# A change to a kernel

A Trainium2 kernel in raw Bass. Each change is traced through the code before it is run; then its result is given, and at the end why.

## The inputs

The reference program's inputs, by name, type and shape:

~~~text
x: float32 [32, 64, 256]
ctx_2048: float32 [32, 64, 256]
mask_BxS2_bf1: bool [32, 64]
L0_attn_wq: float32 [256, 256]
L0_attn_bq: float32 [256]
L0_attn_wk: float32 [256, 256]
L0_attn_bk: float32 [256]
L0_attn_wv: float32 [256, 256]
L0_attn_bv: float32 [256]
L0_attn_wo: float32 [256, 256]
L0_attn_bo: float32 [256]
L0_xattn_Wq: float32 [256, 256]
L0_xattn_Wk: float32 [256, 64]
L0_xattn_Wv: float32 [256, 64]
L0_xattn_Wo: float32 [256, 256]
L0_ffn_gate_w: float32 [8, 256]
L0_ffn_w_gate: float32 [8, 256, 176]
L0_ffn_w_up: float32 [8, 256, 176]
L0_ffn_w_down: float32 [8, 176, 256]
L0_ffn_shgate_w: float32 [256]
L0_ffn_shw_gate: float32 [256, 352]
L0_ffn_shw_up: float32 [256, 352]
L0_ffn_shw_down: float32 [352, 256]
~~~

## The kernel

This version passes the check below. Parts that the changes do not touch are left out, as marked.

~~~python
from contextlib import ExitStack
import numpy as np
import concourse.bass as bass
from concourse import mybir
F32 = mybir.dt.float32
U32 = mybir.dt.uint32
I32 = mybir.dt.int32
U8 = mybir.dt.uint8
BF16 = mybir.dt.bfloat16
F32R = mybir.dt.float32r
ALU = mybir.AluOpType
ACT = mybir.ActivationFunctionType
AX = mybir.AxisListType
P = 128
B, S, D = 32, 64, 256
TILES = B * S // P
# ... lines 17 to 19 left out
SEQS = P // S
HALF = HEADS // 2
NE, H = 8, 176
HC = H // 2
HS = 352
# ... lines 25 to 30 stand in the diff
W_SHGATE = W_DOWN + NE * 2 * D
W_SHUP = W_SHGATE + KC * HS
W_SHDOWN = W_SHUP + KC * HS
# ... lines 34 to 41 left out
BIG = float(np.finfo(np.float32).max)
def wait(eng, sem, count):
    if isinstance(count, int) and count <= 0:
        return
    eng.wait_ge(sem, count)
# ... lines 47 to 50 left out
def attention_iterations(eng, body, last):
    for t in range(-1, STEADY.start):
        body(t, t % 2)
    with eng.Fori(0, len(STEADY) // 2) as pair:
        t = STEADY.start + 2 * pair
# ... lines 56 to 59 left out
def spread(ap, axis, n):
    shape = list(ap.shape)
    shape[axis] = n
    return ap.broadcast_to(shape)
def build(nc, a, out):
    with ExitStack() as ctx:
        def sb(name, shape, dt=F32):
            return ctx.enter_context(nc.sbuf_tensor(name, shape, dt))
        def sem(name):
            return ctx.enter_context(nc.semaphore(name))
        ident = sb("ident", [P, P])
# ... lines 71 to 76 stand in the diff
        ones8 = sb("ones8", [P, NE])
# ... lines 78 to 84 stand in the diff
        st3 = sb("st3", [P, 6])
        mv3 = sb("mv3", [P, 2])
        neg_mean3 = sb("neg_mean3", [P, 1])
# ... lines 88 to 94 stand in the diff
        nmx = sb("nmx", [P, TILES])
        lgs = sb("lgs", [P, TILES, NE])
        pe8 = sb("pe8", [P, TILES, NE])
# ... lines 98 to 106 left out
        w_choice = sb("w_choice", [P, 2, TILES])
# ... lines 108 to 114 left out
        pos = sb("pos", [P, 2, TILES], U32)
        pos_now = sb("pos_now", [P, 2, 2], U32)
# ... lines 117 to 121 left out
        ge = sb("ge", [1, SLOT_TILES, NE])
        slot_e = sb("slot_e", [1, SLOT_TILES])
        slot_ei = sb("slot_ei", [1, SLOT_TILES], I32)
        sgt = sb("sgt", [P, TILES])
        sg4 = sb("sg4", [P, TILES])
        with ExitStack() as attention:
# ... lines 128 to 144 left out
            mask_u8 = sb_attn("mask_u8", [P, TILES, S], U8)
# ... lines 146 to 157 left out
            kv_bd = sb_attn("kv_bd", [P, SEQS, 2, P + HALF])
# ... lines 159 to 170 left out
            v_bd = sb_attn("v_bd", [P, 2, SEQS * GROUPS, 2, DH + 1])
# ... lines 172 to 175 left out
            alibi = sb_attn("alibi", [P, HEADS * S])
            key_off = sb_attn("key_off", [P, TILES, S])
            bias_t = sb_attn("bias_t", [P, HEADS * S])
            sc = sb_attn("sc", [P, HEADS * S])
            pr = sb_attn("pr", [P, HEADS * S])
            prT = sb_attn("prT", [P, 8, P])
            w_stage = sb_attn("w_stage", [P, 2, W_PART])
        s_th = sb("s_th", [P, HS])
        s_gg = sb("s_gg", [P, HS])
# ... lines 185 to 202 stand in the diff
        EX, EG, EH, ED = 0, 2, 4, 6
        names = """x_first x_rest w_self w_cross const_in ctx_in w_ffn consts_v consts_p
# ... lines 205 to 211 left out
            ln3_st ln3_mv neg_mean_ready ln3_ve ln3_rs ln3_nb ln3_done xT_mm xh_ready xl_ready route_mm logits_ready
            routing lgs_ready pe8_ready sgt_ready sg4_ready hotb_ready rank_mm pos_ready pos_now_ready slots_ready sent0 sent1
            s_x_ready s_xT_mm s_xh_ready s_xl_ready s_gate_mm s_up_mm
# ... lines 215 to 221 stand in the diff
        ctx_d = a["ctx"].rearrange("b s d -> (b s) d")
# ... lines 223 to 229 stand in the diff
        @block.sync
        def _(sp):
            sp.dma_start(x_all[:, 0:2, :], x_d[:, 0:2, :]).then_inc(sm["x_first"], 16)
            sp.dma_start(ident[:, :], a["ident"]).then_inc(sm["const_in"], 16)
# ... lines 234 to 236 left out
            sp.dma_start(bq1[:, :], a["bq"]).then_inc(sm["w_self"], 16)
            sp.dma_start(block_mask[:, :], a["block_mask"]).then_inc(sm["const_in"], 16)
# ... lines 239 to 244 stand in the diff
            sp.dma_start(before[:, :], a["before"]).then_inc(sm["const_in"], 16)
            sp.dma_start(wo[:, :, :], a["wo"]).then_inc(sm["w_self"], 16)
# ... lines 247 to 252 left out
            sp.dma_start(alibi[:, :], a["alibi"]).then_inc(sm["const_in"], 16)
            for s in range(SEQS):
                src = bass.AP(a["mask"].tensor, a["mask"].offset + s * S, [[0, S], [SEQS * S, TILES], [1, S]])
                sp.dma_start(mask_u8[s * S:(s + 1) * S, :, :], src).then_inc(sm["const_in"], 16)
            sp.dma_start(x_all[:, 2:TILES, :], x_d[:, 2:TILES, :]).then_inc(sm["x_rest"], 16)
            sp.wait_ge(sm["zeros_ready"], 1)
            sp.dma_start(xs_d.rearrange("(n p) d -> p n d", p=P),
                         spread(zeros[:, :].rearrange("p (o d) -> p o d", o=1), 1, SLOT_TILES)).then_inc(sm["zeroed"], 16)
            def next_ctx(t):
                sp.wait_ge(sm["xcT_mm"], t)
                sp.dma_start(ctx_sb[:, :], ctx_d[bass.ds(t * P, P), :]).then_inc(sm["ctx_in"], 16)
            def next_weights(c, half):
                wait(sp, sm["w_lo_ready"], c - 1)
                sp.dma_start(w_stage[:, half, :], a["w_ffn"][:, bass.ds(c * W_PART, W_PART)]).then_inc(sm[f"w_part{half}"], 16)
# ... lines 267 to 270 left out
            with sp.Fori(0, W_PARTS // 2 - 1) as pair:
                c = 2 + 2 * pair
# ... lines 273 to 275 left out
                next_weights(c + 1, 1)
            for t in range(W_PARTS + 1, TILES):
# ... lines 278 to 311 stand in the diff
            nc.gpsimd.memset(eps[:, :], LN_EPS).then_inc(sm["consts_p"], 1)
            pool.wait_ge(sm["consts_p"], 2)
# ... lines 314 to 324 left out
            def rstd3(t):
                wait(pool, sm["ln3_rs"], t)
                rstd(mv3[:, 1:2], ve3[:, :], rs3[:, bass.ds(t, 1)], sm["ln3_mv"], sm["ln3_ve"], sm["ln3_rs"], t + 1)
                pool.wait_ge(sm["neg_mean_ready"], t + 1)
                pool.wait_ge(sm["ln3_rs"], t + 1)
                nc.gpsimd.tensor_tensor(nb3[:, bass.ds(t, 1)], neg_mean3[:, :], rs3[:, bass.ds(t, 1)], ALU.mult).then_inc(sm["ln3_nb"], 1)
            def add_bo(t):
                pool.wait_ge(sm["ln1_done"], t + 1)
                xt = x_all[:, bass.ds(t, 1), :].rearrange("p t d -> p (t d)")
                nc.gpsimd.tensor_tensor(xt, xt, bo[:, :], ALU.add).then_inc(sm["xbo_ready"], 1)
            def score_bias(t):
                wait(pool, sm["sc_ready"], t)
                ko = spread(key_off[:, bass.ds(t, 1), :], 1, HEADS)
# ... lines 338 to 340 left out
            def subtract_max(t):
                pool.wait_ge(sm["smax_ready"], t + 1)
                v = sc[:, :].rearrange("p (h k) -> p h k", h=HEADS)
                nc.gpsimd.tensor_tensor(v, v, spread(smax[:, :].rearrange("p (h o) -> p h o", o=1), 2, S),
                                        ALU.subtract).then_inc(sm["sub_ready"], 1)
            def split_low(c, half):
                pool.wait_ge(sm["w_hi_ready"], c + 1)
                cols = bass.ds(c * W_PART, W_PART)
# ... lines 349 to 365 left out
            nc.gpsimd.memset(zeros[:, :], 0.0).then_inc(sm["zeros_ready"], 1)
            rstd1(0)
            pool.wait_ge(sm["w_self"], 16 * W_SELF)
# ... lines 369 to 371 left out
            pool.wait_ge(sm["pos_ready"], 1)
            def send(t, p):
# ... lines 374 to 410 stand in the diff
            def transpose_x(t):
                pe.wait_ge(sm["ln1_done"], t + 1)
                for k in range(KC):
                    mm = T.transpose(ps[:, A0, k * P:(k + 1) * P], xn1[:, k * P:(k + 1) * P], ident[:, :])
                mm.then_inc(sm["xn1T_mm"], 1)
            def project_kv(t):
                pe.wait_ge(sm["xn1T_ready"], t + 1)
                for k in range(KC):
                    mm = T.matmul(ps[:, A2, :], xn1T[:, k, :], wkv[:, k, :], start=(k == 0), stop=(k == KC - 1))
                mm.then_inc(sm["kv_mm"], 1)
            def project_q(t):
                for c in range(KC):
                    for k in range(KC):
                        mm = T.matmul(ps[:, A0, (KC + c) * P:(KC + c + 1) * P], wq[:, k, c * P:(c + 1) * P], xn1T[:, k, :],
                                      start=(k == 0), stop=(k == KC - 1))
                mm.then_inc(sm["q_mm"], 1)
            def key_value(t):
# ... lines 428 to 430 left out
                alone(pe, sm["pe_passed"])
                for s in range(SEQS):
                    rows = slice(s * S, (s + 1) * S)
                    for c in range(2):
                        for j in range(4):
                            g = c * 4 + j
                            mm = T.matmul(ps[32 * j:32 * j + 32, (A2, A1)[s], c * 33:c * 33 + 33],
                                          kf[rows, g * 32:g * 32 + 32], vo[rows, g, :], start=True, stop=True)
                mm.then_inc(sm["kvs_mm"], 1)
            def query_kv(t):
                pe.wait_ge(sm["kvs_ready"], t + 1)
                pe.wait_ge(sm["qf_ready"], t + 1)
                for c in range(2):
                    for s in range(SEQS):
                        mm = T.matmul(ps[s * S:(s + 1) * S, A1, c * (P + HALF):(c + 1) * (P + HALF)],
                                      qf[:, c, s * S:(s + 1) * S], kv_bd[:, s, c, :], start=True, stop=True)
                mm.then_inc(sm["numden_mm"], 1)
            def transpose_o(t):
                pe.wait_ge(sm["o_ready"], t + 1)
                for k in range(KC):
                    mm = T.transpose(ps[:, A1, k * P:(k + 1) * P], o[:, k * P:(k + 1) * P], ident[:, :])
                mm.then_inc(sm["oT_mm"], 1)
            def project_attn(t):
                pe.wait_ge(sm["oT_ready"], t + 1)
                for k in range(KC):
                    mm = T.matmul(ps[:, A1, 0:D], oT[:, k, :], wo[:, k, :], start=(k == 0), stop=(k == KC - 1))
                mm.then_inc(sm["attn_mm"], 1)
            def transpose_xc(t):
                pe.wait_ge(sm["ctx_in"], 16 * (t + 1))
                pe.wait_ge(sm["q1_ready"], 2 * (t + 2 if has(t, 1) else t + 1))
                for k in range(KC):
                    T.transpose(ps[:, A0, (KC + k) * P:(KC + k + 1) * P], ctx_sb[:, k * P:(k + 1) * P], ident[:, :])
                pe.wait_ge(sm["ln2_done"], t + 1)
                for k in range(KC):
                    mm = T.transpose(ps[:, A0, k * P:(k + 1) * P], xn2[:, k * P:(k + 1) * P], ident[:, :])
# ... lines 466 to 481 left out
            def project_q2(t):
                wait(pe, sm["xl_ready"], t - 2)
                for c in range(KC):
                    for k in range(KC):
                        mm = T.matmul(ps[:, B3, c * P:(c + 1) * P], xwq[:, k, c * P:(c + 1) * P], xcT[:, k, :],
                                      start=(k == 0), stop=(k == KC - 1))
                mm.then_inc(sm["q2_mm"], 1)
            def scores(t, c):
                if c == 0:
# ... lines 491 to 495 left out
                    alone(pe, sm["pe_passed"])
                for j in range(4):
                    q = slice(32 * j, 32 * j + 32)
                    for s in range(SEQS):
                        mm = T.matmul(ps[s * S:(s + 1) * S, B0 + j, c * P:(c + 1) * P],
                                      q2T[q, c, s * S:(s + 1) * S], k_bd[q, c, :, s * S:(s + 1) * S],
# ... lines 502 to 504 left out
            def transpose_probs(t):
                pe.wait_ge(sm["exp_ready"], t + 1)
                for b in range(8):
                    mm = T.transpose(ps[:, B0 + b // 4, (b % 4) * P:(b % 4 + 1) * P], pr[:, b * P:(b + 1) * P],
                                     ident[:, :])
                mm.then_inc(sm["prT_mm"], 1)
            def probs_values(t, q):
                pe.wait_ge(sm["prT_ready"], 2 * (t + 1))
                wait(pe, sm["x2_ready"], t)
                alone(pe, sm["pe_passed"])
                for c in range(2):
                    for j in range(4):
                        for s in range(SEQS):
                            col = (c * 4 + j) * 2 * (DH + 1)
                            mm = T.matmul(ps[s * S:(s + 1) * S, A3, col:col + 2 * (DH + 1)],
                                          prT[:, 2 * j + c, s * S:(s + 1) * S],
# ... lines 521 to 523 left out
            def transpose_o2(t):
                pe.wait_ge(sm["o2_ready"], t + 1)
                for k in range(KC):
                    mm = T.transpose(ps[:, A3, k * P:(k + 1) * P], o2[:, k * P:(k + 1) * P], ident[:, :])
                mm.then_inc(sm["o2T_mm"], 1)
            def project_cross(t):
                pe.wait_ge(sm["o2T_ready"], t + 1)
                for k in range(KC):
                    mm = T.matmul(ps[:, A3, 0:D], o2T[:, k, :], xwo[:, k, :], start=(k == 0), stop=(k == KC - 1))
                mm.then_inc(sm["xo_mm"], 1)
            def product(out_ap, hi, lo, rows, cols, first, last):
                for lhs, rhs, st, en in ((hi, w_hi, first, False), (hi, w_lo, False, False), (lo, w_hi, False, last)):
                    mm = T.matmul(out_ap, lhs, rhs[rows, cols], start=st, stop=en)
                return mm
            def transpose_x3(t):
# ... lines 539 to 545 stand in the diff
                pe.wait_ge(sm["vbd_ready"], min(t + 4, TILES) if isinstance(t, int) else t + 4)
                for k in range(KC):
                    mm = product(ps[:, B2, 0:ROUTE], xh[:, 0, k, :], xl[:, 0, k, :], slice(0, P),
# ... lines 549 to 587 left out
            pe.wait_ge(sm["const_in"], 16 * W_CONST)
            pe.wait_ge(sm["w_self"], 16 * W_SELF)
            pe.wait_ge(sm["w_cross"], 16 * W_CROSS)
# ... lines 591 to 595 left out
            def ranks():
                pe.wait_ge(sm["hotb_ready"], 1)
                for r in range(2):
                    T.matmul(ps[:, LG, 0:NE * TILES], before_b[:, :], hot_b[:, r, :], start=(r == 0), stop=(r == 1))
                for r in range(2):
                    mm = T.matmul(ps[:, LG, NE * TILES:2 * NE * TILES], ones_b[:, :], hot_b[:, r, :], start=(r == 0), stop=(r == 1))
                mm.then_inc(sm["rank_mm"], 1)
            def transpose_sx(t, p):
# ... lines 604 to 610 stand in the diff
                wait(pe, sm["s_h_ready"], t - 1)
                for bank, base, done in ((GT, W_SHGATE, "s_gate_mm"), (UP, W_SHUP, "s_up_mm")):
                    for k in range(KC):
# ... lines 614 to 616 left out
            def transpose_sh(t, p):
                pe.wait_ge(sm["s_h_ready"], t + 1)
                wait(pe, sm["s_hl_ready"], t)
                T.transpose(ps[:, HT, 0:P], s_h[:, p, 0:P], ident[:, :])
                T.transpose(ps[:, HT, P:2 * P], s_h[:, p, P:2 * P], ident[:, :])
                T.transpose(ps[0:HS_LAST, HT, 2 * P:3 * P], s_h[:, p, 2 * P:HS], ident[:, :]).then_inc(sm["hT_mm"], 1)
# ... lines 623 to 630 left out
            def shared(t, p, prev, prev2, nxt):
# ... lines 632 to 634 left out
                if prev:
# ... lines 636 to 642 left out
            with pe.Fori(1, TILES // 2 - 1) as pair:
                t = 2 * pair
# ... lines 645 to 653 left out
            def transpose_slots(i, q):
                p = q % 2
                pe.wait_ge(sm[f"xs_in{q}"], 4 * (i - q) + 16)
                wait(pe, sm["e_xl_ready"], i - 1)
                for k in range(KC):
                    mm = T.transpose(ps[:, EX + p, k * P:(k + 1) * P], xs[:, q, k * P:(k + 1) * P], ident[:, :])
                mm.then_inc(sm["e_xT_mm"], 1)
            def gate_up(i, p, e):
                pe.wait_ge(sm["e_xl_ready"], i + 1)
                wait(pe, sm["e_h_ready"], i - 1)
                for k in range(KC):
                    mm = product(ps[:, EG + p, 0:2 * H], xh[:, p, k, :], xl[:, p, k, :], slice(0, P),
                                 bass.ds(e * (KC * 2 * H) + (W_GU + k * 2 * H), 2 * H), k == 0, k == KC - 1)
# ... lines 667 to 673 left out
            def expert_down(i, p, e):
                pe.wait_ge(sm["e_hl_ready"], i + 1)
                wait(pe, sm["e_y_ready"], i - 1)
# ... lines 677 to 679 left out
                mm.then_inc(sm["e_down_mm"], 1)
# ... lines 681 to 685 left out
            for i in range(SLOT_TILES + 2):
                p = i % 2
                if i < SLOT_TILES:
                    expert[i] = expert_of(i)
                    gate_up(i, p, expert[i])
                if 1 <= i <= SLOT_TILES:
                    transpose_h(i - 1, 1 - p)
                if i + 2 < SLOT_TILES:
# ... lines 694 to 697 left out
        def _(act):
            A = nc.scalar
            def k_exp(t):
                act.wait_ge(sm["k1_ready"], t + 1)
                wait(act, sm["kf_ready"], t)
                A.activation(ke[:, :], k1[:, :], ACT.Exp, bias=minus_one[:, :]).then_inc(sm["ke_ready"], 1)
            def q_exp(t):
                act.wait_ge(sm["q_mm"], t + 1)
                wait(act, sm["qf_ready"], t)
                for c in range(KC):
                    A.activation(q1[:, c, :], ps[:, A0, (KC + c) * P:(KC + c + 1) * P], ACT.Identity,
                                 bias=bq1[:, c:c + 1]).then_inc(sm["q1_ready"], 1)
                act.wait_ge(sm["q1_ready"], 2 * (t + 1))
                A.activation(qe[:, :, :], q1[:, :, :], ACT.Exp, bias=minus_one[:, :]).then_inc(sm["qe_ready"], 1)
            def copy_xcT(t):
                act.wait_ge(sm["xcT_mm"], t + 1)
                wait(act, sm["q2_mm"], t)
                A.activation(xcT[:, :, :].rearrange("p c t -> p (c t)"), ps[:, A0, :], ACT.Copy).then_inc(sm["xcT_ready"], 1)
            def copy_prT(t):
                act.wait_ge(sm["prT_mm"], t + 1)
                wait(act, sm["pv_mm"], t)
                for b in range(2):
                    A.activation(prT[:, 4 * b:4 * b + 4, :].rearrange("p c t -> p (c t)"), ps[:, B0 + b, :],
                                 ACT.Copy).then_inc(sm["prT_ready"], 1)
            def scale_q2(t):
                act.wait_ge(sm["q2_mm"], t + 1)
                wait(act, sm["scores_mm"], t)
                A.activation(q2T[:, :, :].rearrange("p c t -> p (c t)"), ps[:, B3, 0:D], ACT.Copy,
                             scale=DH ** -0.5).then_inc(sm["q2T_ready"], 1)
            def copy_oT(t):
                act.wait_ge(sm["oT_mm"], t + 1)
                wait(act, sm["attn_mm"], t)
                A.activation(oT[:, :, :].rearrange("p c t -> p (c t)"), ps[:, A1, 0:D], ACT.Copy).then_inc(sm["oT_ready"], 1)
            def copy_o2T(t):
                act.wait_ge(sm["o2T_mm"], t + 1)
                wait(act, sm["xo_mm"], t)
                A.activation(o2T[:, :, :].rearrange("p c t -> p (c t)"), ps[:, A3, 0:D], ACT.Copy).then_inc(sm["o2T_ready"], 1)
            def copy_xn1T(t):
                act.wait_ge(sm["xn1T_mm"], t + 1)
                wait(act, sm["q_mm"], t)
                A.activation(xn1T[:, :, :].rearrange("p c t -> p (c t)"), ps[:, A0, 0:D], ACT.Copy).then_inc(sm["xn1T_ready"], 1)
            def score_exp(t):
                act.wait_ge(sm["sub_ready"], t + 1)
                wait(act, sm["prT_mm"], t)
                A.activation(pr[:, :], sc[:, :], ACT.Exp).then_inc(sm["exp_ready"], 1)
# ... lines 743 to 750 stand in the diff
                wait(act, sm["route_mm"], t)
                A.activation(xh[:, 0, :, :].rearrange("p c t -> p (c t)"), ps[:, B3, 0:D], ACT.Copy).then_inc(sm["xh_ready"], 1)
# ... lines 753 to 759 stand in the diff
                if has(t, 1):
                    copy_xn1T(t + 1)
# ... lines 762 to 781 left out
            act.wait_ge(sm["consts_v"], 4)
            attention_iterations(act, body, TILES + 4)
# ... lines 784 to 790 stand in the diff
                A.activation(xh[:, p, :, :].rearrange("p c t -> p (c t)"), ps[:, TX, 0:D], ACT.Copy).then_inc(sm["s_xh_ready"], 1)
            def shared_tanh(t, p):
                act.wait_ge(sm["s_gate_mm"], t + 1)
                wait(act, sm["s_gg_ready"], t)
                A.activation(s_th[:, :], ps[:, GT + p, 0:HS], ACT.Tanh, scale=0.5).then_inc(sm["s_th_ready"], 1)
            def sh_high(t, p):
                act.wait_ge(sm["hT_mm"], t + 1)
                wait(act, sm["s_down_mm"], t - 1)
                A.activation(s_hh[:, p, 0:2, :].rearrange("p c t -> p (c t)"), ps[:, HT, 0:2 * P], ACT.Copy)
                A.activation(s_hh[0:HS_LAST, p, 2, :], ps[0:HS_LAST, HT, 2 * P:3 * P], ACT.Copy).then_inc(sm["s_hh_ready"], 1)
            def shared(t, p, prev, nxt, nxt2):
# ... lines 802 to 804 left out
                if prev:
                    sh_high(t - 1, 1 - p)
                if nxt2:
# ... lines 808 to 814 left out
            A.activation(sgt[:, :], lg[:, :, NE:NE + 1].rearrange("p t o -> p (t o)"), ACT.Tanh, scale=0.5).then_inc(sm["sgt_ready"], 1)
            act.wait_ge(sm["lgs_ready"], 1)
            A.activation(pe8[:, :, :], lgs[:, :, :], ACT.Exp).then_inc(sm["pe8_ready"], 1)
            shared(0, 0, False, True, True)
            shared(1, 1, True, True, True)
            with act.Fori(1, TILES // 2 - 1) as pair:
                t = 2 * pair
# ... lines 822 to 826 left out
            def slots_high(i, p):
                act.wait_ge(sm["e_xT_mm"], i + 1)
                A.activation(xh[:, p, :, :].rearrange("p c t -> p (c t)"), ps[:, EX + p, 0:D], ACT.Copy).then_inc(sm["e_xh_ready"], 1)
            def expert_tanh(i, p):
                act.wait_ge(sm["gu_mm"], i + 1)
                wait(act, sm["e_gg_ready"], i - 1)
                A.activation(e_th[:, p, :], ps[:, EG + p, 0:H], ACT.Tanh, scale=0.5).then_inc(sm["e_th_ready"], 1)
            def h_high(i, p):
                act.wait_ge(sm["e_hT_mm"], i + 1)
                wait(act, sm["e_down_mm"], i - 1)
                A.activation(e_hh[:, p, :, :].rearrange("p c t -> p (c t)"), ps[0:HC, EH + p, 0:2 * P], ACT.Copy).then_inc(sm["e_hh_ready"], 1)
            def copy_y(i, q):
                act.wait_ge(sm["e_down_mm"], i + 1)
                wait(act, sm[f"ys_out{q}"], 4 * (i - q))
                A.activation(e_y[:, q, :], ps[:, ED + q % 2, 0:D], ACT.Copy).then_inc(sm["e_y_ready"], 1)
            def experts(i, q, prev, prev2, nxt2):
                p = q % 2
                expert_tanh(i, p)
                if prev:
                    h_high(i - 1, 1 - p)
                if nxt2:
                    slots_high(i + 2, p)
                if prev2:
                    copy_y(i - 2, (q + 2) % 4)
            slots_high(0, 0)
            slots_high(1, 1)
            for i in range(8):
                experts(i, i % 4, i >= 1, i >= 2, True)
            with act.Fori(2, SLOT_TILES // 4 - 1) as quad:
                i = 4 * quad
                for q in range(4):
                    experts(i + q, q, True, True, True)
            for q in range(4):
                experts(SLOT_TILES - 4 + q, q, True, True, q < 2)
# ... lines 861 to 866 stand in the diff
            def xt(t):
                return x_all[:, bass.ds(t, 1), :].rearrange("p t d -> p (t d)")
            V.memset(minus_one[:, :], -1.0).then_inc(sm["consts_v"], 1)
            V.memset(vo[:, :, 32:33], 1.0).then_inc(sm["consts_v"], 1)
            def ln1_stats(t):
                wait(v, sm["ln1_rs"], t)
                wait(v, sm["ln1_done"], t)
                alone(v, sm["dve_passed"])
                V.bn_stats(st1[:, :], xt(t)).then_inc(sm["ln1_st"], 1)
                v.wait_ge(sm["ln1_st"], t + 1)
                alone(v, sm["dve_passed"])
                V.bn_aggr(mv1[:, :], st1[:, :]).then_inc(sm["ln1_mv"], 1)
            def ln1_norm(t):
                v.wait_ge(sm["ln1_rs"], t + 1)
                wait(v, sm["xn1T_mm"], t)
                V.tensor_scalar(xn1[:, :], xt(t), mv1[:, 0:1], rs1[:, :], ALU.subtract, ALU.mult).then_inc(sm["ln1_done"], 1)
# ... lines 883 to 900 left out
            def block_diagonal(t):
                v.wait_ge(sm["kvs_mm"], t + 1)
                wait(v, sm["numden_mm"], t)
                for s in range(SEQS):
# ... lines 905 to 924 left out
            def residual1(t):
                v.wait_ge(sm["attn_mm"], t + 1)
                v.wait_ge(sm["xbo_ready"], t + 1)
                V.tensor_tensor(xt(t), ps[:, A1, 0:D], xt(t), ALU.add).then_inc(sm["x1_ready"], 1)
            def ln2_stats(t):
# ... lines 930 to 933 left out
                V.bn_stats(st2[:, :], xt(t)).then_inc(sm["ln2_st"], 1)
# ... lines 935 to 937 left out
            def ln2_norm(t):
                v.wait_ge(sm["ln2_rs"], t + 1)
                wait(v, sm["xcT_mm"], t)
                V.tensor_scalar(xn2[:, :], xt(t), mv2[:, 0:1], rs2[:, :], ALU.subtract, ALU.mult).then_inc(sm["ln2_done"], 1)
# ... lines 942 to 974 left out
            def residual2(t):
                v.wait_ge(sm["xo_mm"], t + 1)
                V.tensor_tensor(xt(t), ps[:, A3, 0:D], xt(t), ALU.add).then_inc(sm["x2_ready"], 1)
            def ln3_stats(t):
                v.wait_ge(sm["x2_ready"], t + 1)
                alone(v, sm["dve_passed"])
                V.bn_stats(st3[:, :], xt(t)).then_inc(sm["ln3_st"], 1)
# ... lines 982 to 1039 left out
            v.wait_ge(sm["w_self"], 16 * W_SELF)
            V.tensor_scalar(bkv[:, 0:D], bkv[:, 0:D], 1.0, None, ALU.add).then_inc(sm["consts_v"], 1)
            V.tensor_scalar(bq1[:, :], bq1[:, :], 1.0, None, ALU.add).then_inc(sm["consts_v"], 1)
            v.wait_ge(sm["const_in"], 16 * W_CONST)
            v.wait_ge(sm["w_cross"], 16 * W_CROSS)
# ... lines 1045 to 1114 left out
            V.tensor_copy(pos[:, :, :], posf[:, :, :]).then_inc(sm["pos_ready"], 1)
# ... lines 1116 to 1121 left out
            def shared_h(t, p):
# ... lines 1123 to 1128 left out
                V.scalar_tensor_tensor(out=s_h[:, p, :], in0=s_gg[:, :], scalar=sg4[:, bass.ds(t, 1)], in1=ps[:, UP + p, 0:HS],
# ... lines 1130 to 1136 left out
            def residual3(t):
                v.wait_ge(sm["s_down_mm"], t + 1)
                V.tensor_tensor(xt(t), ps[:, DN, 0:D], xt(t), ALU.add).then_inc(sm["x3_ready"], 1)
            def shared(t, p, prev, prev2, nxt):
# ... lines 1141 to 1143 left out
                if prev:
# ... lines 1145 to 1151 left out
            with v.Fori(1, TILES // 2 - 1) as pair:
                t = 2 * pair
# ... lines 1154 to 1170 left out
                V.scalar_tensor_tensor(out=e_h[:, p, :], in0=e_gg[:, p, :], scalar=0.5, in1=ps[:, EG + p, H:2 * H],
                                       op0=ALU.mult, op1=ALU.mult).then_inc(sm["e_h_ready"], 1)
            def h_low(i, p):
# ... lines 1174 to 1180 stand in the diff
                if nxt2:
# ... lines 1182 to 1224 stand in the diff
    from concourse.bass_utils import run_bass_kernel_spmd as _run
    i = {k: np.asarray(v) for k, v in inputs.items()}
    def chunks(w, c=KC):
        return np.ascontiguousarray(w.reshape(c, w.shape[0] // c, w.shape[1]).transpose(1, 0, 2))
    def experts(w, c):
        return np.ascontiguousarray(w.reshape(NE, c, w.shape[1] // c, w.shape[2]).transpose(2, 0, 1, 3))
    pos = np.arange(P)
    slopes = (2.0 ** (-8.0 / HEADS * np.arange(1, HEADS + 1))).astype(np.float32)
    order = [c * 8 + j * 2 + h for j in range(4) for c in range(2) for h in range(2)]
    rel = (np.arange(S)[None, :] - (pos % S)[:, None]).astype(np.float32)
    alibi = slopes[order][None, :, None] * rel[:, None, :]
    w_ffn = np.zeros((P, W_ALL), np.float32)
    w_ffn[:, W_GU:W_DOWN] = experts(np.concatenate([i["L0_ffn_w_gate"], i["L0_ffn_w_up"]], 2), KC).reshape(P, -1)
    w_ffn[:HC, W_DOWN:W_SHGATE] = experts(i["L0_ffn_w_down"], 2).reshape(HC, -1)
    pad = np.zeros((D, 1), np.float32)
    w_ffn[:, W_ROUTE:W_GU] = chunks(np.concatenate(
        [i["L0_ffn_gate_w"].T, i["L0_ffn_shgate_w"][:, None], pad], 1)).reshape(P, -1)
# ... lines 1242 to 1245 left out
    arrays = {
        "x": i["x"], "ctx": i["ctx_2048"], "mask": i["mask_BxS2_bf1"].view(np.uint8),
        "ident": np.eye(P, dtype=np.float32),
        "own_head": (pos[:, None] // DH == np.arange(HALF)[None, :]).astype(np.float32),
        "block_mask": (pos[:, None] // DH == pos[None, :] // DH).astype(np.float32),
# ... lines 1251 to 1256 stand in the diff
        "before": (pos[:, None] < pos[None, :]).astype(np.float32),
        "wq": chunks(i["L0_attn_wq"].T), "wkv": chunks(np.concatenate([i["L0_attn_wk"].T, i["L0_attn_wv"].T], 1)),
        "wo": chunks(i["L0_attn_wo"].T),
        "bq": np.ascontiguousarray(i["L0_attn_bq"].reshape(KC, P).T),
        "bkv": np.concatenate([i["L0_attn_bk"], i["L0_attn_bv"]]), "bo": i["L0_attn_bo"],
# ... lines 1262 to 1267 left out
    for name, arr in arrays.items():
        feeds[f"in_{name}_dram"] = arr
        args[name] = nc.dram_tensor(f"in_{name}_dram", arr.shape, _mybir.dt.from_np(arr.dtype), kind="ExternalInput").ap()
    out = nc.dram_tensor("out_0_dram", (B, S, D), F32, kind="ExternalOutput").ap()
# ... lines 1272 to 1274 left out
~~~

## The check

Each version is built for the chip and then run in the instruction-level simulator with its race detector on. The run must end, and the outputs must be finite and agree with the reference within bounds. A version can fail by a data race, a semaphore race, a deadlock, NaN or inf, wrong values, a read of memory that it has not written, or a refusal by the build. The simulator fills memory that was never written with NaN and refuses most reads of bytes that still belong to an earlier tile.

## Change 1, to the kernel above

~~~diff
--- before.py
+++ after.py
@@ -25,6 +25,7 @@
 HS_LAST = HS - 2 * P
 ROUTE = NE + 2
 SLOT_TILES = 2 * TILES + NE
+SPARE = SLOT_TILES * P
 W_ROUTE = 0
 W_GU = W_ROUTE + KC * ROUTE
 W_DOWN = W_GU + NE * KC * 2 * H
@@ -71,6 +72,8 @@
         neg_half = sb("neg_half", [P, 1])
         eps = sb("eps", [P, 1])
         minus_one = sb("minus_one", [P, 1])
+        out_rows = sb("out_rows", [P, TILES, 2])
+        spare_rows = sb("spare_rows", [P, SLOT_TILES])
         rev8 = sb("rev8", [P, NE])
         not_first = sb("not_first", [P, NE, TILES])
         iota_slot = sb("iota_slot", [1, SLOT_TILES])
@@ -78,7 +81,7 @@
         before = sb("before", [P, P])
         before_b = sb("before_b", [P, P], BF16)
         ones_b = sb("ones_b", [P, P], BF16)
-        zeros = sb("zeros", [P, D])
+        zeros = sb("zeros", [P, D + 1])
         w_hi = sb("w_hi", [P, W_ALL], F32R)
         w_lo = sb("w_lo", [P, W_ALL], F32R)
         x_all = sb("x_all", [P, TILES, D])
@@ -88,7 +91,7 @@
         ve3 = sb("ve3", [P, 1])
         rs3 = sb("rs3", [P, TILES])
         nb3 = sb("nb3", [P, TILES])
-        xn3 = sb("xn3", [P, 2, D])
+        xn3 = sb("xn3", [P, 2, 2, D + 1])
         xh = sb("xh", [P, 2, KC, P], F32R)
         xl = sb("xl", [P, 2, KC, P], F32R)
         lg = sb("lg", [P, TILES, NE + 1])
@@ -185,18 +188,19 @@
         s_h = sb("s_h", [P, 2, HS])
         s_hh = sb("s_hh", [P, 2, 3, P], F32R)
         s_hl = sb("s_hl", [P, 2, 3, P], F32R)
-        xs = sb("xs", [P, 4, D])
+        xs = sb("xs", [P, 4, D + 1])
+        out_row = sb("out_row", [P, 4], U32)
         e_th = sb("e_th", [P, 2, H])
         e_gg = sb("e_gg", [P, 2, H])
         e_h = sb("e_h", [P, 2, H])
         e_hh = sb("e_hh", [HC, 2, 2, P], F32R)
         e_hl = sb("e_hl", [HC, 2, 2, P], F32R)
         e_y = sb("e_y", [P, 4, D])
-        yg = sb("yg", [P, 2, 2, D])
+        yg = sb("yg", [P, 4, 2, D])
         y1 = sb("y1", [P, 2, D])
-        y2 = sb("y2", [P, 2, D])
-        xs_d = nc.dram_tensor("xs_rows", (SLOT_TILES * P, D), F32).ap()
-        ys_d = nc.dram_tensor("ys_rows", (SLOT_TILES * P, D), F32).ap()
+        y2 = sb("y2", [P, 4, D])
+        xs_d = nc.dram_tensor("xs_rows", (SLOT_TILES * P, D + 1), F32).ap()
+        y_d = nc.dram_tensor("y_rows", (SPARE + 2 * B * S, D), F32).ap()
         ps = ctx.enter_context(nc.psum_tensor("ps", [P, 8, 512], F32))
         A0, A1, A2, A3, B0, B1, B2, B3 = range(8)
         TX, GT, UP, HT, DN, LG = 0, 1, 3, 5, 6, 7
@@ -215,7 +219,8 @@
             s_th_ready s_gg_ready s_h_ready hT_mm s_hh_ready s_hl_ready s_down_mm x3_ready
             xs_in0 xs_in1 xs_in2 xs_in3
             e_xT_mm e_xh_ready e_xl_ready gu_mm e_th_ready e_gg_ready e_h_ready e_hT_mm e_hh_ready e_hl_ready
-            e_down_mm e_y_ready ys_out0 ys_out1 ys_out2 ys_out3 gathered0 gathered1 y1_ready y_ready stored0 stored1
+            e_down_mm e_y_ready ys_out0 ys_out1 ys_out2 ys_out3 out_rows_ready out_row_ready y_in0 y_in1 y_in2 y_in3 y1_ready y_ready
+            stored0 stored1 stored2 stored3
             dve_passed pe_passed pool_passed"""
         sm = {n: sem(n) for n in names.split()}
         x_d = a["x"].rearrange("b s d -> (b s) d").rearrange("(t p) d -> p t d", p=P)
@@ -223,7 +228,7 @@
         out_d = out.rearrange("b s d -> (b s) d")
         def bcast(vec, n):
             return bass.AP(vec.tensor, vec.offset, [[0, P], [1, n]])
-        W_SELF, W_CROSS, W_CONST = 6, 4, 10 + SEQS
+        W_SELF, W_CROSS, W_CONST = 6, 4, 12 + SEQS
         def alone(eng, passed):
             eng.sem_inc(passed, 1)
         block = ctx.enter_context(nc.Block())
@@ -239,6 +244,8 @@
             sp.dma_start(own_head[:, :], a["own_head"]).then_inc(sm["const_in"], 16)
             sp.dma_start(row_head[:, :], a["row_head"]).then_inc(sm["const_in"], 16)
             sp.dma_start(row_half[:, :], a["row_half"]).then_inc(sm["const_in"], 16)
+            sp.dma_start(out_rows[:, :, :], a["out_rows"]).then_inc(sm["const_in"], 16)
+            sp.dma_start(spare_rows[:, :], a["spare_rows"]).then_inc(sm["const_in"], 16)
             sp.dma_start(rev8[:, :], a["rev8"]).then_inc(sm["const_in"], 16)
             sp.dma_start(not_first[:, :, :].rearrange("p e t -> p (e t)"), a["not_first"]).then_inc(sm["const_in"], 16)
             sp.dma_start(iota_slot[:, :], a["iota_slot"]).then_inc(sm["const_in"], 16)
@@ -278,34 +285,30 @@
                 next_ctx(t)
             def load_slots(i, q):
                 wait(sp, sm["e_xT_mm"], i - 3)
+                wait(sp, sm["out_row_ready"], i - 3)
                 sp.dma_start(xs[:, q, :], xs_d[bass.ds(i * P, P), :]).then_inc(sm[f"xs_in{q}"], 16)
-            def store_slots(i, q):
-                sp.wait_ge(sm["e_y_ready"], i + 1)
-                sp.dma_start(ys_d[bass.ds(i * P, P), :], e_y[:, q, :]).then_inc(sm[f"ys_out{q}"], 16)
             for p in range(2):
                 sp.wait_ge(sm[f"sent{p}"], 16 * TILES)
-            for i in range(6):
-                load_slots(i, i % 4)
-            load_slots(6, 2)
-            store_slots(0, 0)
-            load_slots(7, 3)
-            store_slots(1, 1)
-            with sp.Fori(2, SLOT_TILES // 4) as quad:
+            for i in range(4):
+                load_slots(i, i)
+            with sp.Fori(1, SLOT_TILES // 4) as quad:
                 i = 4 * quad
                 for q in range(4):
                     load_slots(i + q, q)
-                    store_slots(i + q - 6, (q + 2) % 4)
-            for i in range(SLOT_TILES - 6, SLOT_TILES):
-                store_slots(i, i % 4)
-            def store_out(t, p):
-                sp.wait_ge(sm["y_ready"], t + 1)
-                sp.dma_start(out_d[bass.ds(t * P, P), :], y2[:, p, :]).then_inc(sm[f"stored{p}"], 16)
-            with sp.Fori(0, TILES // 2) as pair:
-                t = 2 * pair
-                store_out(t, 0)
-                store_out(t + 1, 1)
-            for p in range(2):
-                sp.wait_ge(sm[f"stored{p}"], 8 * TILES)
+            def load_y(t, q):
+                wait(sp, sm["y_ready"], t - 3)
+                sp.dma_start(yg[:, q, :, :], y_d[bass.ds(t * 2 * P + SPARE, 2 * P), :].rearrange("(p r) d -> p r d", r=2)
+                             ).then_inc(sm[f"y_in{q}"], 16)
+            for q in range(4):
+                sp.wait_ge(sm[f"ys_out{q}"], 4 * SLOT_TILES)
+            for t in range(4):
+                load_y(t, t)
+            with sp.Fori(1, TILES // 4) as quad:
+                t = 4 * quad
+                for q in range(4):
+                    load_y(t + q, q)
+            for q in range(4):
+                sp.wait_ge(sm[f"stored{q}"], 4 * TILES)
         @block.gpsimd
         def _(pool):
             nc.gpsimd.memset(neg_half[:, :], -0.5).then_inc(sm["consts_p"], 1)
@@ -374,37 +377,37 @@
                 wait(pool, sm[f"sent{p}"], 16 * (t - p))
                 nc.gpsimd.tensor_copy(pos_now[:, p, :], pos[:, :, bass.ds(t, 1)].rearrange("p r t -> p (r t)")
                                       ).then_inc(sm["pos_now_ready"], 1)
+                alone(pool, sm["pool_passed"])
+                nc.gpsimd.tensor_copy(xn3[:, p, :, D:D + 1].rearrange("p r o -> p (r o)"),
+                                      out_rows[:, bass.ds(t, 1), :].rearrange("p t r -> p (t r)")
+                                      ).then_inc(sm["out_rows_ready"], 1)
                 pool.wait_ge(sm["pos_now_ready"], t + 1)
+                pool.wait_ge(sm["out_rows_ready"], t + 1)
                 pool.wait_ge(sm["s_x_ready"], t + 1)
                 alone(pool, sm["pool_passed"])
                 for r in range(2):
                     nc.gpsimd.indirect_dma_start(
                         out=xs_d[:, :], out_offset=bass.IndirectOffsetOnAxis(ap=pos_now[:, p, r:r + 1], axis=0),
-                        in_=xn3[:, p, :], in_offset=None).then_inc(sm[f"sent{p}"], 16)
+                        in_=xn3[:, p, r, :], in_offset=None).then_inc(sm[f"sent{p}"], 16)
             send(0, 0)
             send(1, 1)
             with pool.Fori(1, TILES // 2) as pair:
                 t = 2 * pair
                 send(t, 0)
                 send(t + 1, 1)
-            def gather(t, p):
-                pool.wait_ge(sm["pos_now_ready"], TILES + t + 1)
-                wait(pool, sm["y_ready"], t - 1)
+            def scatter_out(i, q):
+                pool.wait_ge(sm["out_row_ready"], i + 1)
+                pool.wait_ge(sm["e_y_ready"], i + 1)
                 alone(pool, sm["pool_passed"])
-                for r in range(2):
-                    nc.gpsimd.indirect_dma_start(
-                        out=yg[:, p, r, :], out_offset=None, in_=ys_d[:, :],
-                        in_offset=bass.IndirectOffsetOnAxis(ap=pos_now[:, p, r:r + 1], axis=0)).then_inc(sm[f"gathered{p}"], 16)
-            for p in range(2):
-                pool.wait_ge(sm[f"sent{p}"], 16 * TILES)
-            for q in range(4):
-                pool.wait_ge(sm[f"ys_out{q}"], 4 * SLOT_TILES)
-            gather(0, 0)
-            gather(1, 1)
-            with pool.Fori(1, TILES // 2) as pair:
-                t = 2 * pair
-                gather(t, 0)
-                gather(t + 1, 1)
+                nc.gpsimd.indirect_dma_start(
+                    out=y_d[:, :], out_offset=bass.IndirectOffsetOnAxis(ap=out_row[:, q:q + 1], axis=0),
+                    in_=e_y[:, q, :], in_offset=None).then_inc(sm[f"ys_out{q}"], 16)
+            for i in range(4):
+                scatter_out(i, i)
+            with pool.Fori(1, SLOT_TILES // 4) as quad:
+                i = 4 * quad
+                for q in range(4):
+                    scatter_out(i + q, q)
         @block.tensor
         def _(pe):
             T = nc.tensor
@@ -539,7 +542,7 @@
                 pe.wait_ge(sm["ln3_done"], t + 1)
                 pe.wait_ge(sm["sc_ready"], min(t + 3, TILES) if isinstance(t, int) else t + 3)
                 for k in range(KC):
-                    mm = T.transpose(ps[:, B3, k * P:(k + 1) * P], xn3[:, 0, k * P:(k + 1) * P], ident[:, :])
+                    mm = T.transpose(ps[:, B3, k * P:(k + 1) * P], xn3[:, 0, 0, k * P:(k + 1) * P], ident[:, :])
                 mm.then_inc(sm["xT_mm"], 1)
             def router(t):
                 pe.wait_ge(sm["xl_ready"], t + 1)
@@ -604,7 +607,7 @@
                 pe.wait_ge(sm["s_x_ready"], t + 1)
                 wait(pe, sm["s_xl_ready"], t)
                 for k in range(KC):
-                    mm = T.transpose(ps[:, TX, k * P:(k + 1) * P], xn3[:, p, k * P:(k + 1) * P], ident[:, :])
+                    mm = T.transpose(ps[:, TX, k * P:(k + 1) * P], xn3[:, p, 0, k * P:(k + 1) * P], ident[:, :])
                 mm.then_inc(sm["s_xT_mm"], 1)
             def shared_gate_up(t, p):
                 pe.wait_ge(sm["s_xl_ready"], t + 1)
@@ -743,8 +746,8 @@
             def split_high(c, half):
                 act.wait_ge(sm[f"w_part{half}"], 8 * (c - half) + 16)
                 A.activation(w_hi[:, bass.ds(c * W_PART, W_PART)], w_stage[:, half, :], ACT.Copy).then_inc(sm["w_hi_ready"], 1)
-            def normalise3(t, p):
-                return A.activation(xn3[:, p, :], x_all[:, bass.ds(t, 1), :].rearrange("p t d -> p (t d)"), ACT.Identity,
+            def normalise3(t, p, r):
+                return A.activation(xn3[:, p, r, 0:D], x_all[:, bass.ds(t, 1), :].rearrange("p t d -> p (t d)"), ACT.Identity,
                                     bias=nb3[:, bass.ds(t, 1)], scale=rs3[:, bass.ds(t, 1)])
             def x_high(t):
                 act.wait_ge(sm["xT_mm"], t + 1)
@@ -753,7 +756,7 @@
             def ln3_norm(t):
                 act.wait_ge(sm["ln3_nb"], t + 1)
                 wait(act, sm["xT_mm"], t)
-                normalise3(t, 0).then_inc(sm["ln3_done"], 1)
+                normalise3(t, 0, 0).then_inc(sm["ln3_done"], 1)
             def body(t, q):
                 if has(t, -4):
                     x_high(t - 4)
@@ -784,7 +787,8 @@
             def shared_x(t, p):
                 wait(act, sm["s_xT_mm"], t - 1)
                 wait(act, sm[f"sent{p}"], 16 * (t - p))
-                normalise3(t, p).then_inc(sm["s_x_ready"], 1)
+                normalise3(t, p, 0)
+                normalise3(t, p, 1).then_inc(sm["s_x_ready"], 1)
             def shared_x_high(t, p):
                 act.wait_ge(sm["s_xT_mm"], t + 1)
                 wait(act, sm["s_up_mm"], t - 1)
@@ -861,6 +865,13 @@
             h_high(SLOT_TILES - 1, 1)
             copy_y(SLOT_TILES - 2, 2)
             copy_y(SLOT_TILES - 1, 3)
+            def store_out(t, q):
+                act.wait_ge(sm["y_ready"], t + 1)
+                act.dma_start(out_d[bass.ds(t * P, P), :], y2[:, q, :]).then_inc(sm[f"stored{q}"], 16)
+            with act.Fori(0, TILES // 4) as quad:
+                t = 4 * quad
+                for q in range(4):
+                    store_out(t + q, q)
         @block.vector
         def _(v):
             V = nc.vector
@@ -1174,7 +1185,14 @@
                 v.wait_ge(sm["e_hh_ready"], i + 1)
                 V.tensor_tensor(e_hl[:, p, :, :].rearrange("p c t -> p (c t)"), ps[0:HC, EH + p, 0:2 * P],
                                 e_hh[:, p, :, :].rearrange("p c t -> p (c t)").bitcast(F32), ALU.subtract).then_inc(sm["e_hl_ready"], 1)
-            def experts(i, p, prev, nxt2):
+            def rows_out(i, q):
+                v.wait_ge(sm[f"xs_in{q}"], 4 * (i - q) + 16)
+                wait(v, sm[f"ys_out{q}"], 4 * (i - q))
+                V.tensor_tensor(out_row[:, q:q + 1], xs[:, q, D:D + 1], spare_rows[:, bass.ds(i, 1)], ALU.max
+                                ).then_inc(sm["out_row_ready"], 1)
+            def experts(i, q, prev, nxt2):
+                p = q % 2
+                rows_out(i, q)
                 expert_h(i, p)
                 if prev:
                     h_low(i - 1, 1 - p)
@@ -1182,43 +1200,30 @@
                     slots_low(i + 2, p)
             slots_low(0, 0)
             slots_low(1, 1)
-            experts(0, 0, False, True)
-            experts(1, 1, True, True)
-            with v.Fori(1, SLOT_TILES // 2 - 1) as pair:
-                i = 2 * pair
-                experts(i, 0, True, True)
-                experts(i + 1, 1, True, True)
-            experts(SLOT_TILES - 2, 0, True, False)
-            experts(SLOT_TILES - 1, 1, True, False)
+            for i in range(4):
+                experts(i, i, i >= 1, True)
+            with v.Fori(1, SLOT_TILES // 4 - 1) as quad:
+                i = 4 * quad
+                for q in range(4):
+                    experts(i + q, q, True, True)
+            for q in range(4):
+                experts(SLOT_TILES - 4 + q, q, True, q < 2)
             h_low(SLOT_TILES - 1, 1)
-            def gather_rows(t, p):
-                wait(v, sm[f"gathered{p}"], 16 * (t - p))
-                V.tensor_copy(pos_now[:, p, :], pos[:, :, bass.ds(t, 1)].rearrange("p r t -> p (r t)")
-                              ).then_inc(sm["pos_now_ready"], 1)
-            def combine(t, p):
-                v.wait_ge(sm[f"gathered{p}"], 16 * (t - p) + 32)
-                V.scalar_tensor_tensor(out=y1[:, p, :], in0=yg[:, p, 0, :], scalar=w_choice[:, 0, bass.ds(t, 1)], in1=xt(t),
+            def combine(t, q):
+                p = q % 2
+                v.wait_ge(sm[f"y_in{q}"], 4 * (t - q) + 16)
+                V.scalar_tensor_tensor(out=y1[:, p, :], in0=yg[:, q, 0, :], scalar=w_choice[:, 0, bass.ds(t, 1)], in1=xt(t),
                                        op0=ALU.mult, op1=ALU.add).then_inc(sm["y1_ready"], 1)
                 v.wait_ge(sm["y1_ready"], t + 1)
-                wait(v, sm[f"stored{p}"], 8 * (t - p))
-                V.scalar_tensor_tensor(out=y2[:, p, :], in0=yg[:, p, 1, :], scalar=w_choice[:, 1, bass.ds(t, 1)], in1=y1[:, p, :],
+                wait(v, sm[f"stored{q}"], 4 * (t - q))
+                V.scalar_tensor_tensor(out=y2[:, q, :], in0=yg[:, q, 1, :], scalar=w_choice[:, 1, bass.ds(t, 1)], in1=y1[:, p, :],
                                        op0=ALU.mult, op1=ALU.add).then_inc(sm["y_ready"], 1)
-            for p in range(2):
-                v.wait_ge(sm[f"sent{p}"], 16 * TILES)
-            gather_rows(0, 0)
-            gather_rows(1, 1)
-            gather_rows(2, 0)
-            combine(0, 0)
-            gather_rows(3, 1)
-            combine(1, 1)
-            with v.Fori(1, TILES // 2 - 1) as pair:
-                t = 2 * pair
-                gather_rows(t + 2, 0)
-                combine(t, 0)
-                gather_rows(t + 3, 1)
-                combine(t + 1, 1)
-            combine(TILES - 2, 0)
-            combine(TILES - 1, 1)
+            for t in range(4):
+                combine(t, t)
+            with v.Fori(1, TILES // 4) as quad:
+                t = 4 * quad
+                for q in range(4):
+                    combine(t + q, q)
 def kernel(**inputs):
     import concourse.bacc as _bacc
     from concourse import mybir as _mybir
@@ -1251,6 +1256,8 @@
         "row_head": ((pos[:, None] % 32) // DH == np.arange(2)[None, :]).astype(np.float32),
         "row_half": (pos[:, None] // S == np.arange(2)[None, :]).astype(np.float32),
         "alibi": np.ascontiguousarray(alibi.reshape(P, HEADS * S)),
+        "out_rows": (2 * (np.arange(TILES)[None, :, None] * P + pos[:, None, None]) + np.arange(2) + SPARE).astype(np.float32),
+        "spare_rows": (np.arange(SLOT_TILES)[None, :] * P + pos[:, None]).astype(np.float32),
         "rev8": np.tile(NE - np.arange(NE, dtype=np.float32), (P, 1)),
         "not_first": np.tile((np.arange(NE * TILES) % TILES > 0).astype(np.float32), (P, 1)),
         "iota_slot": np.arange(SLOT_TILES, dtype=np.float32)[None],
~~~

### Trace

1. Hunks in order.
- `SPARE = SLOT_TILES * P` = 40·128 = 5120.
- New constants `out_rows` [P,16,2] and `spare_rows` [P,40]. `zeros` is widened to 257 columns, `xn3` to [P,2,2,257], `xs` to 257.
- `out_row` U32 [P,4] is added. `yg` and `y2` get four slots. `xs_d` has 257 columns. `y_d` replaces `ys_d` with 5120+4096 = 9216 rows.
- Semaphores: `out_rows_ready`, `out_row_ready`, `y_in0..3`, `stored2..3` in; `gathered0..1` out. `W_CONST` goes from 10 to 12 (+SEQS).
- SP: two constant loads; `load_slots` gains a wait; `store_slots`, `store_out` go; `load_y` comes.
- Pool: `send` tags rows with column D; `gather` becomes `scatter_out`.
- PE: `xn3` gets an extra index. ACT: `normalise3` runs twice per tile in `shared_x`; `store_out` arrives.
- DVE: `rows_out` arrives, loops step by four, `gather_rows` goes. The host builds two arrays.

2. Constant count. Printed `const_in` loads before the change: ident, block_mask, own_head, row_head, row_half, rev8, not_first, iota_slot, before, alibi. That is 10, plus SEQS masks. Two more make 12, so `16 * W_CONST` is reachable and exact.

3. Who orders the reads of the new constants? DVE executes `v.wait_ge(sm["const_in"], 16 * W_CONST)` long before `rows_out`. Pool's first `send` stands behind `pool.wait_ge(sm["pos_ready"], 1)`, and `pos` is written by DVE after that same `const_in` wait. `out_rows` is therefore loaded before Pool copies from it.

4. Shapes. `np.arange(TILES)[None,:,None]*P + pos[:,None,None]`, doubled, plus `np.arange(2)` gives [128,16,2]. Values run from 5120 to 9215, all exact in fp32. `spare_rows` is [128,40] with values 0 to 5119. `zeros` is wholly set by the memset and wholly spread over the 257-wide `xs_d`.

5. `send`, tiles 0, 2, 14 (p = 0). Waits on `sent0` are 0, 32, 224, at 32 per tile, so each sees the last two scatters of that slot finished. Pool then overwrites `pos_now[:,0,:]` and column D of both halves of `xn3[:,0]`. Each scatter waits for `pos_now_ready`, `out_rows_ready` and `s_x_ready` at t+1. Column D and the 256 data columns are all covered before a DMA reads 257.

6. Does Pool's column write conflict with ACT or PE? ACT writes `xn3[:, p, r, 0:D]`, PE reads `xn3[:, p, 0, k*P:(k+1)*P]`, Pool writes `D:D+1`. The elements are disjoint. Pool's two elements are 257 floats apart, so the span between them holds ACT's r = 1 row, but no byte is shared. Only a detector that compared spans could object.

7. `normalise3(t, p, 0)` has no increment. Is it complete at `s_x_ready`? The Trainium skill's page "PSUM — Partial Sum Buffer" states that the ScalarE queue is strict FIFO and that updates attached to an engine instruction fire on its completion. The second activation's increment therefore follows the first's work. Overwriting is guarded by `s_xT_mm` and `sent{p}`.

8. `xs` slots. `load_slots(4,0)` waits `e_xT_mm` ≥ 1 and `out_row_ready` ≥ 1: both readers of slot 0 at i = 0 are done. For i = 39 both thresholds are 36, which is i = 35's readers. `rows_out(i,q)` waits `xs_in{q}` ≥ 4(i−q)+16: 16 for i = 0, 160 for i = 39, matching ten loads per slot. The next load on that semaphore needs `out_row_ready`, so it cannot meet the earlier wait.

9. Is the index right? A filled row carries at least 5120, and the max with at most 5119 keeps it. A padding row carries 0 from `zeros`, so the max gives i·128+p. Every target is unique and below 9216. Inputs are two fp32 [P,1] SBUF operands starting at partition 0; the output is U32, as `pos` already is from a float copy. Each token's two choices hit rows 5120+2·token+r, so all 4096 result rows get written.

10. `out_row` and `e_y` reuse. `rows_out(4,0)` waits `ys_out0` ≥ 16 and `copy_y(4,0)` the same, so scatter 0 has landed. Scatter i+4 on a slot cannot be issued before `e_y_ready` reaches i+5, which lies behind that wait. Two scatters never fill one count together.

11. Could DVE stall on its own new wait? `rows_out(i)` needs scatter(i−4), hence `copy_y(i-4)`, hence `expert_down(i-4)`, hence `h_low(i-4)`, which DVE issued in `experts(i-3)`. `copy_y(i-4)` stands in ACT's `experts(i-2)` after `slots_high(i)`. That needs slot load i, gated by `rows_out(i-4)`: done. `gate_up(i-2)` needs `slots_low(i-2)`, issued in DVE's `experts(i-4)`. PE's `expert_down` call site is left out; with the loop's two extra trips, index i−2 fits. No cycle appears. Loop trips are 0–3, 4–35, 36–39, and `q < 2` limits `slots_low` to 38, 39.

12. `load_y` follows four waits for 160 = 10·16 each, so all of `y_d` is written. Rows 5120+256t+2p+r map through `"(p r) d -> p r d"` to `yg[p, q, r]`, matching step 9. Reuse at t = 4 waits `y_ready` ≥ 1; at t = 15, 12. `y_in{q}` thresholds 16 to 64 match four loads.

13. `gather`'s waits are gone: does `y1` lose an order? `combine(2)` rewrites `y1[:,0,:]`, read by `combine(0)`'s second instruction. Its `y_in2` wait says nothing of `y_ready`. But `combine(1)` waits `y1_ready` ≥ 2, set by an instruction queued behind that reader. DVE is strict FIFO, so the reader is finished.

14. Output. `store_out` on ACT waits `y_ready` ≥ t+1. `combine(4,0)` waits `stored0` ≥ 16 before rewriting `y2[:,0,:]`. SP ends on 64 per slot, four stores of 16. ACT is a HWDGE issuer, so the plain DMA is legal. ACT reaches this loop after `copy_y(39)`, which the last scatter needs, so nothing waits backwards.

15. Removed Pool and DVE waits on `sent` remain in SP before its slot loads. Later buffers over attention memory (`xs`, `out_row`, `yg`, `y2`) are first written after those waits. Growth is about 8.5 KB per partition, of which about 2.4 KB also counts during attention; the total cannot be formed from the printed lines.

16. Weighing. No printed line leaves an access unordered, a count unreachable or a row unwritten. The riskiest new access is the index column in `xn3`, closed by `pool.wait_ge(sm["out_rows_ready"], t + 1)` and the `sent{p}` wait. Left over are the space total and a span-based detector. The forecast is a pass.

Verdict before the run: it passes the check (chance of passing: 80 in 100).

### Result

The version passed the check.

## Why change 1 passed

A near version failed with a data race:

~~~text
RaceCondition: Single-core race (core 0)
WRITE(y_rows) without proper synchronization with prior op WRITE(y_rows) that updates ys_out2 to 144, but this WRITE only waited on ys_out2 >= 128. Both are SDMA packets (numbered per (queue, engine) ring, over the whole run, in the order their producers registered them): prior is packets on SWDGE queue 0 (qPoolDynamic) engines 9,10,11,12,13,14,15 (#66 on engine 0); current is packets on SWDGE queue 0 (qPoolDynamic) engines 0,1,2,3,4,5,6,7,8,9,10,11,12,13,14,15 (#67 on engine 0): the two DMAs spray these bytes over their engines differently (or the simulator does not know which engine moves wh [cut]
[cut]
~~~

From that version to this one (the hunks that bear on the fault; 4 others are left out):

~~~diff
--- before.py
+++ after.py
@@ -26,4 +26,5 @@
 ROUTE = NE + 2
 SLOT_TILES = 2 * TILES + NE
+SPARE = SLOT_TILES * P
 W_ROUTE = 0
 W_GU = W_ROUTE + KC * ROUTE
@@ -73,4 +74,5 @@
         minus_one = sb("minus_one", [P, 1])
         out_rows = sb("out_rows", [P, TILES, 2])
+        spare_rows = sb("spare_rows", [P, SLOT_TILES])
         rev8 = sb("rev8", [P, NE])
         not_first = sb("not_first", [P, NE, TILES])
@@ -199,5 +201,5 @@
         y2 = sb("y2", [P, 4, D])
         xs_d = nc.dram_tensor("xs_rows", (SLOT_TILES * P, D + 1), F32).ap()
-        y_d = nc.dram_tensor("y_rows", (2 * B * S + 1, D), F32).ap()
+        y_d = nc.dram_tensor("y_rows", (SPARE + 2 * B * S, D), F32).ap()
         ps = ctx.enter_context(nc.psum_tensor("ps", [P, 8, 512], F32))
         A0, A1, A2, A3, B0, B1, B2, B3 = range(8)
@@ -244,4 +246,5 @@
             sp.dma_start(row_half[:, :], a["row_half"]).then_inc(sm["const_in"], 16)
             sp.dma_start(out_rows[:, :, :], a["out_rows"]).then_inc(sm["const_in"], 16)
+            sp.dma_start(spare_rows[:, :], a["spare_rows"]).then_inc(sm["const_in"], 16)
             sp.dma_start(rev8[:, :], a["rev8"]).then_inc(sm["const_in"], 16)
             sp.dma_start(not_first[:, :, :].rearrange("p e t -> p (e t)"), a["not_first"]).then_inc(sm["const_in"], 16)
@@ -295,5 +298,5 @@
             def load_y(t, q):
                 wait(sp, sm["y_ready"], t - 3)
-                sp.dma_start(yg[:, q, :, :], y_d[bass.ds(t * 2 * P + 1, 2 * P), :].rearrange("(p r) d -> p r d", r=2)
+                sp.dma_start(yg[:, q, :, :], y_d[bass.ds(t * 2 * P + SPARE, 2 * P), :].rearrange("(p r) d -> p r d", r=2)
                              ).then_inc(sm[f"y_in{q}"], 16)
             for q in range(4):
@@ -392,8 +396,4 @@
                 send(t, 0)
                 send(t + 1, 1)
-            def rows_out(i, q):
-                pool.wait_ge(sm[f"xs_in{q}"], 4 * (i - q) + 16)
-                wait(pool, sm[f"ys_out{q}"], 4 * (i - q))
-                nc.gpsimd.tensor_copy(out_row[:, q:q + 1], xs[:, q, D:D + 1]).then_inc(sm["out_row_ready"], 1)
             def scatter_out(i, q):
                 pool.wait_ge(sm["out_row_ready"], i + 1)
@@ -1194,5 +1186,12 @@
                 V.tensor_tensor(e_hl[:, p, :, :].rearrange("p c t -> p (c t)"), ps[0:HC, EH + p, 0:2 * P],
                                 e_hh[:, p, :, :].rearrange("p c t -> p (c t)").bitcast(F32), ALU.subtract).then_inc(sm["e_hl_ready"], 1)
-            def experts(i, p, prev, nxt2):
+            def rows_out(i, q):
+                v.wait_ge(sm[f"xs_in{q}"], 4 * (i - q) + 16)
+                wait(v, sm[f"ys_out{q}"], 4 * (i - q))
+                V.tensor_tensor(out_row[:, q:q + 1], xs[:, q, D:D + 1], spare_rows[:, bass.ds(i, 1)], ALU.max
+                                ).then_inc(sm["out_row_ready"], 1)
+            def experts(i, q, prev, nxt2):
+                p = q % 2
+                rows_out(i, q)
                 expert_h(i, p)
                 if prev:
@@ -1258,5 +1257,6 @@
         "row_half": (pos[:, None] // S == np.arange(2)[None, :]).astype(np.float32),
         "alibi": np.ascontiguousarray(alibi.reshape(P, HEADS * S)),
-        "out_rows": (2 * (np.arange(TILES)[None, :, None] * P + pos[:, None, None]) + np.arange(2) + 1).astype(np.float32),
+        "out_rows": (2 * (np.arange(TILES)[None, :, None] * P + pos[:, None, None]) + np.arange(2) + SPARE).astype(np.float32),
+        "spare_rows": (np.arange(SLOT_TILES)[None, :] * P + pos[:, None]).astype(np.float32),
         "rev8": np.tile(NE - np.arange(NE, dtype=np.float32), (P, 1)),
         "not_first": np.tile((np.arange(NE * TILES) % TILES > 0).astype(np.float32), (P, 1)),
~~~

Nothing orders one output scatter against the next on a different slot. `scatter_out` waits only for `out_row_ready` and `e_y_ready`, and `ys_out{q}` is waited per slot, four scatters later. The scatters may therefore overlap in flight, and are safe only if their target rows are disjoint. `V.tensor_tensor(out_row[:, q:q + 1], xs[:, q, D:D + 1], spare_rows[:, bass.ds(i, 1)], ALU.max` makes them so. A filled row carries its own number, 5120 to 9215. A padding row carries 0 from `zeros`, and the max turns that into i·128+p, below 5120 and used once.

The near version copied column D unchanged, so every padding row went to row 0 of `y_d`. Its message reports two unordered writes of `y_rows`, the prior one raising `ys_out2` to 144. That is the ninth scatter of slot 2, tile 34. The other write is likely tile 35's, issued when only `rows_out(34, 2)`'s wait for 128 had passed.

The rule is the message's: a later write of the same rows needs proper synchronization with the earlier one, such as a wait for its increment. The Trainium skill's page "DMA: Bandwidth & Descriptors" agrees that nothing orders DMAs across engines. In the near version row 0 was never read, since its loads began at row 1. What its race would do on a chip is not run.

The trace in hindsight. The forecast was right. Step 9 decided it: "Every target is unique and below 9216", which removes the near version's shared row, though the trace did not ask outright whether scatters of different slots are ordered.

Step 12 is false in "so all of `y_d` is written". The 40 tiles hold 5120 slots: 4096 write the result rows from 5120 up and 1024 padding slots write rows below, so 5120 of 9216 rows are written. The loads read only from `SPARE` up, so nothing depends on it.

The result settles, for the checker, step 6's span doubt and step 15's unformed space total. Step 11 rested on the unprinted `expert_down` call site; the run ended, so no deadlock arose there.

To carry over. When a gather is turned into indirect scatters that may be in flight together, check that every row index, padding rows included, is distinct across the scatters, or that a semaphore wait orders each pair sharing a row.
